# A change to a kernel

A Trainium2 kernel in Tile. Each change is traced through the code before it is run; then its result is given, and at the end why.

## The reference

~~~python
import numpy as np
import jax
import jax.numpy as jnp
def _softmax(x, axis=-1):
    return jax.nn.softmax(x, axis=axis)
def _gelu(x):
    return jax.nn.gelu(x, approximate=True)
def _silu(x):
    return jax.nn.silu(x)
def _sigmoid(x):
    return jax.nn.sigmoid(x)
def _layernorm(x, axis=-1, eps=1e-05):
    m = jnp.mean(x, axis=axis, keepdims=True)
    v = jnp.var(x, axis=axis, keepdims=True)
    return (x - m) / jnp.sqrt(v + eps)
def _scatter_add(tgt, idx, src, axis=0):
    return tgt.at[idx].add(src)
def _segment_sum(src, seg, n):
    return jax.ops.segment_sum(src, seg, n)
kernel_name = 'mk_adaln_d1_jaxref_r8_be4a76'
def setup_inputs(seed: int=0):
    np.random.seed(seed)
    _w = jnp.asarray
    def _L0_attn_setup():
        import jax, jax.numpy as jnp
        import numpy as np
        def _prefix_scan_causal(x, a):
            def combine(c1, c2):
                a1, x1 = c1
                a2, x2 = c2
                return (a2 * a1, a2 * x1 + x2)
            _, h = jax.lax.associative_scan(combine, (a, x), axis=1)
            return h
        key = jax.random.key(seed)
        ks = jax.random.split(key, 4)
        B, S, D = (8, 512, 128)
        scale = 1.0 / np.sqrt(D)
        x = jax.random.normal(ks[0], (B, S, D), dtype=jnp.float32)
        Wg = jax.random.normal(ks[1], (D, D), dtype=jnp.float32) * scale
        Wv = jax.random.normal(ks[2], (D, D), dtype=jnp.float32) * scale
        Wd = jax.random.normal(ks[3], (D, D), dtype=jnp.float32) * scale
        bg = jnp.zeros((D,), jnp.float32)
        bv = jnp.zeros((D,), jnp.float32)
        bd = jnp.full((D,), 1.0, jnp.float32)
        return {'x': x, 'Wg': Wg, 'bg': bg, 'Wv': Wv, 'bv': bv, 'Wd': Wd, 'bd': bd}
    _L0_attn_in = _L0_attn_setup()
    def _L0_ffn_setup():
        import jax, jax.numpy as jnp
        import numpy as np
        D, H, O, E, TOPK = (128, 512, 128, 8, 2)
        B, L = (2, 256)
        ROUTE_SCALE = 1.0
        key = jax.random.key(seed)
        ks = jax.random.split(key, 7)
        gb = float(np.sqrt(6.0 / (E + D)))
        return {'x': jax.random.normal(ks[0], (B, L, D), dtype=jnp.float32), 'gate_w': jax.random.uniform(ks[1], (E, D), jnp.float32, -gb, gb), 'gate_b': jnp.zeros((E,), jnp.float32), 'w1': jax.random.normal(ks[2], (E, D, H), jnp.float32) * 0.02, 'b1': jnp.zeros((E, H), jnp.float32), 'w2': jax.random.normal(ks[3], (E, H, O), jnp.float32) * 0.02, 'b2': jnp.zeros((E, O), jnp.float32)}
    _L0_ffn_in = _L0_ffn_setup()
    _L0_c = _w((lambda *s: np.random.randn(*s).astype(np.float32) * 0.05)(32, 128))
    _L0_wmod = _w((lambda *s: np.random.randn(*s).astype(np.float32) * 0.05)(128, 6 * 128) * 128 ** (-0.5))
    _d = {'L0_attn_x': _L0_attn_in['x'], 'L0_attn_Wg': _L0_attn_in['Wg'], 'L0_attn_bg': _L0_attn_in['bg'], 'L0_attn_Wv': _L0_attn_in['Wv'], 'L0_attn_bv': _L0_attn_in['bv'], 'L0_attn_Wd': _L0_attn_in['Wd'], 'L0_attn_bd': _L0_attn_in['bd'], 'L0_ffn_gate_w': _L0_ffn_in['gate_w'], 'L0_ffn_gate_b': _L0_ffn_in['gate_b'], 'L0_ffn_w1': _L0_ffn_in['w1'], 'L0_ffn_b1': _L0_ffn_in['b1'], 'L0_ffn_w2': _L0_ffn_in['w2'], 'L0_ffn_b2': _L0_ffn_in['b2'], 'L0_c': _L0_c, 'L0_wmod': _L0_wmod}
    _x0 = _d['L0_attn_x']
    _d['L0_attn_x'] = jax.random.normal(jax.random.fold_in(jax.random.key(seed), 1), (32, 256, 128), dtype=_x0.dtype)
    del _x0
    return _d
def reference(L0_attn_x, L0_attn_Wg, L0_attn_bg, L0_attn_Wv, L0_attn_bv, L0_attn_Wd, L0_attn_bd, L0_ffn_gate_w, L0_ffn_gate_b, L0_ffn_w1, L0_ffn_b1, L0_ffn_w2, L0_ffn_b2, L0_c, L0_wmod):
    def _L0_attn_ref(x, Wg, bg, Wv, bv, Wd, bd):
        import jax, jax.numpy as jnp
        import numpy as np
        def _prefix_scan_causal(x, a):
            def combine(c1, c2):
                a1, x1 = c1
                a2, x2 = c2
                return (a2 * a1, a2 * x1 + x2)
            _, h = jax.lax.associative_scan(combine, (a, x), axis=1)
            return h
        g = jax.nn.sigmoid(jnp.einsum('bsd,ed->bse', x, Wg) + bg)
        a = jax.nn.sigmoid(jnp.einsum('bsd,ed->bse', x, Wd) + bd)
        v = jnp.einsum('bsd,ed->bse', x, Wv) + bv
        h = _prefix_scan_causal((1.0 - a) * v, a)
        return h * g
    def _L0_ffn_ref(x, gate_w, gate_b, w1, b1, w2, b2):
        import jax, jax.numpy as jnp
        import numpy as np
        D, H, O, E, TOPK = (128, 512, 128, 8, 2)
        B, L = (2, 256)
        ROUTE_SCALE = 1.0
        Bb, Ll, Dd = x.shape
        N = Bb * Ll
        x_flat = x.reshape(N, Dd)
        logits = x_flat @ gate_w.T + gate_b
        probs = jax.nn.softmax(logits * ROUTE_SCALE, axis=-1)
        topk_vals, topk_idx = jax.lax.top_k(probs, TOPK)
        dense_gate = jnp.zeros((N, E), probs.dtype).at[jnp.arange(N)[:, None], topk_idx].set(topk_vals)
        h = jax.nn.relu(jnp.einsum('nd,edh->neh', x_flat, w1) + b1)
        y = jnp.einsum('neh,eho->neo', h, w2) + b2
        out_flat = jnp.einsum('ne,neo->no', dense_gate, y)
        return out_flat.reshape(Bb, Ll, O)
    x = L0_attn_x
    mod = (_silu(L0_c) @ L0_wmod).reshape(L0_c.shape[0], 6, 1, -1)
    sa, ca, ga, sb, cb, gb = (mod[:, 0], mod[:, 1], mod[:, 2], mod[:, 3], mod[:, 4], mod[:, 5])
    ga = (2 * (ga >= 0) - 1) * jnp.maximum(jnp.abs(ga), 0.25)
    gb = (2 * (gb >= 0) - 1) * jnp.maximum(jnp.abs(gb), 0.25)
    h = _layernorm(x, axis=-1) * (1 + ca) + sa
    x = x + ga * _L0_attn_ref(h, L0_attn_Wg, L0_attn_bg, L0_attn_Wv, L0_attn_bv, L0_attn_Wd, L0_attn_bd)
    h = _layernorm(x, axis=-1) * (1 + cb) + sb
    x = x + gb * _L0_ffn_ref(h, L0_ffn_gate_w, L0_ffn_gate_b, L0_ffn_w1, L0_ffn_b1, L0_ffn_w2, L0_ffn_b2)
    return x
_drawn_inputs = setup_inputs
def setup_inputs(seed=0):
    import zlib
    import numpy as np
    out = dict(_drawn_inputs(seed))
    spreads = {'L0_attn_bg': (0.0, 0.8),
     'L0_attn_bv': (0.0, 0.632),
     'L0_attn_bd': (1.0, 0.6),
     'L0_ffn_gate_b': (0.0, 0.8),
     'L0_ffn_b1': (0.0, 0.8),
     'L0_ffn_b2': (0.0, 0.612)}
    factors = {'L0_ffn_gate_w': 3.684, 'L0_ffn_w1': 6.886, 'L0_ffn_w2': 5.409}
    for name, (base, spread) in spreads.items():
        noise = np.random.default_rng([zlib.crc32(name.encode()), seed]).standard_normal(out[name].shape)
        drawn = base * np.exp(spread * noise) if base else spread * noise
        out[name] = jnp.asarray(drawn.astype(out[name].dtype))
    for name, factor in factors.items():
        out[name] = (out[name] * factor).astype(out[name].dtype)
    return out
~~~

## The kernel

This version passes the check below.

~~~python
from contextlib import ExitStack, nullcontext
import concourse.bass as bass
import concourse.tile as tile
from concourse import mybir
from concourse._compat import with_exitstack
from concourse.masks import make_identity
F32 = mybir.dt.float32
F32R = mybir.dt.float32r
BF16 = mybir.dt.bfloat16
I32 = mybir.dt.int32
U32 = mybir.dt.uint32
AF = mybir.ActivationFunctionType
ALU = mybir.AluOpType
AX = mybir.AxisListType
WAIT = mybir.DependencyInfo(mybir.DependencyClass.Sync, mybir.DependencyReason.DATA)
P = 128
T = 4
BLK = 256
TAKE = (2, 3, 4, 5, 6, 7, 8, 10, 12)
CUT = 9
HEAD = "n0|m0 n1|r0 m1 n2|R0 r1 m2 n3|R1 r2 m3 n4|R2 r3 m4 n5"
LATE = 3
XE = 3
EARLY = 3
PW = 3
AHEAD = (0, 200, 300, 400)
BACK = 2
SKIP = 8
HA = 53
YTB = 8
CLAG = 3
HALF = 15
LN1G = {**{s: 1 for s in range(12)}, 12: 2, 14: 2}
@with_exitstack
def adaln_moe(ctx: ExitStack, tc: tile.TileContext, x, Wg, bg, Wv, bv, Wd, bd,
              gate_w, gate_b, w1, b1, w2, b2, c, wmod, out):
    nc = tc.nc
    NB, S, D = x.shape
    E, _, H = w1.shape
    NH = H // P
    N = NB * S
    ST = T * P
    NS = N // ST
    BPS = ST // S
    JB = T // BPS
    K = 2
    CAP = N + BLK
    NJ = BLK // P
    RW = D + 2
    xf = x.rearrange("b s d -> (b s) d")
    of = out.rearrange("b s d -> (b s) d")
    cp = ctx.enter_context(tc.tile_pool(name="cp", bufs=1))
    dp = ctx.enter_context(tc.tile_pool(name="dp", bufs=1, space=bass.MemoryType.DRAM))
    wk = ctx.enter_context(tc.tile_pool(name="wk", bufs=2))
    bk = ctx.enter_context(tc.tile_pool(name="bk", bufs=3))
    psa = ctx.enter_context(tc.tile_pool(name="psa", bufs=1, space=bass.MemoryType.PSUM))
    psb = ctx.enter_context(tc.tile_pool(name="psb", bufs=1, space=bass.MemoryType.PSUM))
    ct = cp.tile([NB, D], F32, name="ct")
    nc.scalar.dma_start(ct, c)
    xa = cp.tile([P, NS, T, D], F32, name="xa")
    def load_x(s):
        nc.sync.dma_start(xa[:, s], xf[s * ST:(s + 1) * ST].rearrange("(t p) d -> p t d", p=P))
    load_x(0)
    wm = cp.tile([P, 6 * D], F32, name="wm")
    nc.sync.dma_start(wm, wmod)
    rows = cp.tile([P, D], F32, name="rows")
    nc.vector.memset(rows, 0.0)
    for i, b in enumerate((bg, bv, bd)):
        nc.scalar.dma_start(rows[i:i + 1, :], b.rearrange("(o d) -> o d", o=1))
    wls = cp.tile([P, 3, D], F32, name="wls")
    for i, w in enumerate((Wg, Wv, Wd)):
        nc.sync.dma_start(wls[:, i], w)
    nc.sync.dma_start(rows[3:3 + E * NH, :], b1.rearrange("e (k p) -> (e k) p", p=P))
    nc.sync.dma_start(rows[3 + E * NH:3 + E * NH + E, :], gate_w)
    gbb = cp.tile([P, E], F32, name="gbb")
    b2r = cp.tile([E, D], F32, name="b2r")
    for s in range(1, XE):
        load_x(s)
    ident = cp.tile([P, P], F32, name="ident")
    with tc.high_priority():
        make_identity(nc, ident)
    nc.gpsimd.dma_start(gbb, gate_b.partition_broadcast(P))
    nc.gpsimd.dma_start(b2r, b2)
    ones_f = cp.tile([P, P], F32, name="ones_f")
    nc.vector.memset(ones_f, 1.0)
    ones_b = cp.tile([P, P], BF16, name="ones_b")
    nc.vector.memset(ones_b, 1.0)
    tri = cp.tile([P, P], BF16, name="tri")
    nc.gpsimd.affine_select(tri, ones_b, pattern=[[1, P]], compare_op=ALU.is_gt, fill=0.0, base=0, channel_multiplier=-1)
    ones_r = cp.tile([2, P], F32R, name="ones_r")
    nc.vector.tensor_copy(ones_r, ones_f[0:2, :])
    def iota_f(name, n, step):
        ti = cp.tile([P, n], I32, name=name + "i")
        nc.gpsimd.iota(ti, pattern=[[step, n]], base=0, channel_multiplier=0)
        tf = cp.tile([P, n], F32, name=name)
        nc.vector.tensor_copy(tf, ti)
        return tf
    iota8 = iota_f("iota8", E, 1)
    capc = iota_f("capc", E, CAP)
    def full(s):
        return max(0, -((E * (BLK - 1) - K * (s + 1) * ST) // BLK))
    def touched(s):
        return (K * (s + 1) * ST + E * (BLK - 1)) // BLK
    CLS = [CUT] + list(range(TAKE[-1], NS))
    NC = len(CLS)
    CB = CAP // BLK
    iop_i = cp.tile([P, 1], I32, name="iop_i")
    nc.gpsimd.iota(iop_i, pattern=[[1, 1]], base=0, channel_multiplier=1)
    iop = cp.tile([P, 1], F32, name="iop")
    nc.vector.tensor_copy(iop, iop_i)
    ecb = cp.tile([P, NC, E], F32, name="ecb")
    estep = cp.tile([P, NC, E], F32, name="estep")
    nc.vector.memset(estep, 1.0)
    nc.vector.memset(estep[:, :, E - 1:], float(1 - E))
    nc.vector.memset(estep[:, NC - 1, E - 1:], 0.0)
    for q in range(NC):
        nc.vector.tensor_scalar(ecb[:, q], capc, 1.0 / BLK, None, op0=ALU.mult)
    dst = cp.tile([P, NS * T, K], I32, name="dst")
    nc.gpsimd.iota(dst, pattern=[[P, NS * T], [N, K]], base=0, channel_multiplier=1)
    RSQ = 8.0 / 3.0
    with tc.high_priority():
        th = cp.tile([NB, D], F32, name="th")
        nc.scalar.activation(th, ct, AF.Tanh, scale=0.5)
        sl = cp.tile([NB, D], F32, name="sl")
        nc.vector.scalar_tensor_tensor(sl, th, 1.0, ct, op0=ALU.add, op1=ALU.mult)
        pt = psa.tile([P, 512], F32, tag="pq", name="ptsl")
        nc.tensor.transpose(pt[:, :NB], sl, ident[:NB, :NB])
        sT = cp.tile([P, NB], F32, name="sT")
        nc.vector.tensor_scalar(sT, pt[:, :NB], 0.5, None, op0=ALU.mult)
        pm = psa.tile([P, 512], F32, tag="pq", name="pm")
        for j in range(5):
            nc.tensor.matmul(pm[:, j * NB:(j + 1) * NB], wm[:, j * D:(j + 1) * D], sT, start=True, stop=True)
        sa = cp.tile([P, NB], F32, name="sa")
        nc.vector.tensor_copy(sa, pm[:, 0:NB])
        ca = cp.tile([P, NB], F32, name="ca")
        nc.vector.tensor_scalar(ca, pm[:, NB:2 * NB], 1.0, 1.0 / RSQ, op0=ALU.add, op1=ALU.mult)
        sb = cp.tile([P, NB], F32, name="sb")
        nc.vector.tensor_copy(sb, pm[:, 3 * NB:4 * NB])
        cb = cp.tile([P, NB], F32, name="cb")
        nc.vector.tensor_scalar(cb, pm[:, 4 * NB:5 * NB], 1.0, 1.0 / RSQ, op0=ALU.add, op1=ALU.mult)
        def guarded(dst_ap, src, shape, scale, name):
            g = cp.tile(shape[:1] + [3] + shape[1:], F32, name=name)
            nc.vector.tensor_scalar(g[:, 0], src, 0.0, None, op0=ALU.max)
            nc.vector.tensor_scalar(g[:, 2], src, 0.0, -1.0, op0=ALU.min, op1=ALU.mult)
            nc.vector.scalar_tensor_tensor(g[:, 0], g[:, 0], 0.25, g[:, 2], op0=ALU.max, op1=ALU.max)
            nc.vector.tensor_scalar(g[:, 1], src, 0.0, 2.0 * scale, op0=ALU.is_ge, op1=ALU.mult)
            nc.vector.scalar_tensor_tensor(dst_ap, g[:, 1], -scale, g[:, 0], op0=ALU.add, op1=ALU.mult)
        gq = cp.tile([P, NB], F32, name="gq")
        guarded(gq, pm[:, 2 * NB:3 * NB], [P, NB], 0.25, "gm")
        ngq = cp.tile([P, NB], F32, name="ngq")
        nc.vector.tensor_scalar(ngq, gq, -1.0, None, op0=ALU.mult)
    with tc.high_priority():
        pt = psa.tile([P, 512], F32, tag="pt", name="ptw")
        for i in range(3):
            nc.tensor.transpose(pt[:, i * D:(i + 1) * D], wls[:, i], ident)
        wT = cp.tile([P, 3, D], F32, name="wT")
        nc.vector.tensor_copy(wT.rearrange("p a d -> p (a d)"), pt[:, :3 * D])
        pt = psa.tile([P, 512], F32, tag="pz", name="ptrows", bufs=2)
        nc.tensor.transpose(pt[:, :P], rows, ident)
        cols = cp.tile([P, P], F32, name="cols")
        nc.vector.tensor_copy(cols, pt[:, :P])
        hb = cp.tile([P, 3], F32, name="hb")
        nc.vector.tensor_scalar(hb, cols[:, 0:3], 0.5, None, op0=ALU.mult)
    bvc = cols[:, 1:2]
    gwT = cols[:, 3 + E * NH:3 + E * NH + E]
    O_B1 = 2 * H
    WW = 2 * H + NH
    wd = dp.tile([E, P, WW], F32, name="wd")
    wr = cp.tile([P, E, H], F32, name="wr")
    b2w = cp.tile([K, E, D], F32R, name="b2w")
    b2s = cp.tile([E, 2, D], F32R, name="b2s")
    N3 = 3 * NB
    mr3 = cp.tile([N3, D], BF16, name="mr3")
    sel = cp.tile([N3, NB], BF16, name="sel")
    def late_constants():
        nc.vector.tensor_copy(b2s[:, 0], b2r)
        nc.vector.tensor_tensor(b2s[:, 1], b2r, b2s[:, 0], op=ALU.subtract)
        for h in range(2):
            nc.sync.dma_start(b2w[h:h + 1].bitcast(F32), b2s[:, h].bitcast(F32))
        sT3 = cp.tile([P, 3, NB], F32, name="sT3")
        nc.vector.tensor_copy(sT3, sT.unsqueeze(1).to_broadcast([P, 3, NB]))
        pr = psa.tile([P, 512], F32, tag="pq", name="pr")
        nc.tensor.matmul(pr[:N3, :D], sT3.rearrange("p a b -> p (a b)"), wm[:, 5 * D:], start=True, stop=True)
        mr = cp.tile([N3, D], F32, name="mr")
        guarded(mr, pr[:N3, :D], [N3, D], 1.0, "gr")
        nc.vector.tensor_copy(mr3, mr)
        for i in (1, 2, 2):
            w = slice(i * NB, (i + 1) * NB)
            nc.vector.tensor_tensor(mr[w], mr[w], mr3[w], op=ALU.subtract)
            nc.vector.tensor_copy(mr3[w], mr[w])
        nc.vector.tensor_tensor(sel, ident[:N3, 0:NB], ident[:N3, NB:2 * NB], op=ALU.add)
        nc.vector.tensor_tensor(sel, sel, ident[:N3, 2 * NB:N3], op=ALU.add)
    def stage(e):
        w1s = bk.tile([P, H], F32, tag="hh", name=f"w1s{e}")
        nc.sync.dma_start(w1s, w1[e])
        wh = bk.tile([P, WW], F32, tag="ww", name=f"wh{e}", bufs=5)
        nc.scalar.activation(wh[:, :H].bitcast(F32R), w1s, AF.Copy)
        nc.gpsimd.tensor_tensor(wh[:, H:2 * H].bitcast(F32R), w1s, wh[:, :H], op=ALU.subtract)
        nc.gpsimd.tensor_copy(wh[:, O_B1:], cols[:, 3 + e * NH:3 + (e + 1) * NH])
        nc.sync.dma_start(wd[e], wh)
    reg = dp.tile([E * CAP + BLK, RW], F32, name="reg")
    yd = dp.tile([K * N, D], F32, name="yd")
    base = cp.tile([P, E], F32, name="base0")
    nc.vector.tensor_copy(base, capc)
    done = cp.tile([P, E], F32, name="done0")
    nc.vector.memset(done, 0.0)
    pad = cp.tile([P, NJ, RW], F32, name="pad")
    nc.vector.memset(pad, 0.0)
    padi = cp.tile([P, NJ], I32, name="padi")
    nc.gpsimd.iota(padi, pattern=[[P, NJ]], base=K * N, channel_multiplier=1)
    nc.vector.tensor_copy(pad[:, :, D + 1].bitcast(I32), padi)
    def into_reg(ins, group):
        for g in ("scat", "fill", "rows"):
            tc.declare_no_dep(ins, group=g, reason="rows of other pairs")
        tc.add_to_no_dep_group(group, ins)
    f = nc.sync.dma_start(reg[E * CAP:E * CAP + BLK].rearrange("(t p) d -> p t d", p=P), pad)
    tc.add_to_no_dep_group("fill", f.ins)
    mh = cp.tile([P, T, 1], F32, name="mh")
    nc.vector.memset(mh, -0.5)
    def stats(mv, src, name):
        n = src.shape[1]
        st = wk.tile([P, T, 6], F32, tag=f"st{name[0]}", name=f"st{name}")
        for j in range(n):
            nc.vector.bn_stats(st[:, j], src[:, j])
        for j in range(n):
            nc.vector.bn_aggr(mv[:, j], st[:, j])
    def rsqrt(mv, name, s):
        n = mv.shape[1]
        def t1(nm, dt=F32):
            return wk.tile([P, n, 1], dt, tag=f"{nm}{name[0]}{n}", name=f"{nm}{name}")
        v, y, r = t1("nv"), t1("ny"), t1("nr")
        if s < PW:
            nc.vector.tensor_scalar(v, mv[:, :, 1:2], 1e-5, RSQ ** -2, op0=ALU.add, op1=ALU.mult)
            nc.gpsimd.tensor_tensor(y, v, mh[:, :n], op=ALU.pow)
        else:
            t = t1("nt")
            nc.vector.tensor_scalar(v, mv[:, :, 1:2], 1e-5, None, op0=ALU.add)
            nc.vector.tensor_scalar(y.bitcast(I32), v.bitcast(I32), 1, None, op0=ALU.logical_shift_right)
            nc.vector.tensor_scalar(y.bitcast(I32), y.bitcast(I32), -1.0, float(0x5f3759df), op0=ALU.mult, op1=ALU.add)
            nc.vector.tensor_tensor(t, y, y, op=ALU.mult)
            nc.vector.tensor_tensor(t, t, v, op=ALU.mult)
            nc.vector.scalar_tensor_tensor(t, t, -10.0 / 3.0, t, op0=ALU.add, op1=ALU.mult)
            nc.vector.scalar_tensor_tensor(y, t, 5.0, y, op0=ALU.add, op1=ALU.mult)
            nc.vector.tensor_tensor(t, y, y, op=ALU.mult)
            nc.vector.scalar_tensor_tensor(t, t, -0.5 * RSQ ** -2, v, op0=ALU.mult, op1=ALU.mult)
            nc.vector.scalar_tensor_tensor(y, t, 1.5, y, op0=ALU.add, op1=ALU.mult)
        nc.vector.scalar_tensor_tensor(r, mv[:, :, 0:1], -1.0, y, op0=ALU.mult, op1=ALU.mult)
        return y, r
    ln1 = {}
    def a_norm(s):
        g = LN1G.get(s, 0)
        if g:
            mv = wk.tile([P, g * T, 2], F32, tag=f"mva{g}", name=f"mva{s}")
            for i in range(g):
                stats(mv[:, i * T:(i + 1) * T], xa[:, s + i], f"a{s + i}")
            y, r = rsqrt(mv, f"a{s}", s)
            for i in range(g):
                ln1[s + i] = (y[:, i * T:(i + 1) * T], r[:, i * T:(i + 1) * T])
        y, r = ln1[s]
        xn = wk.tile([P, T, D], F32, tag="xn", name=f"xn{s}")
        for j in range(T):
            last = nc.scalar.activation(xn[:, j], xa[:, s, j], AF.Identity, scale=y[:, j], bias=r[:, j])
        return dict(s=s, xn=xn, last=last)
    def early(s, tag, name, bufs=1):
        if s < EARLY:
            return psb.tile([P, ST], F32, tag=tag, name=name, bufs=bufs)
        return psa.tile([P, ST], F32, tag="pt", name=name)
    def a_mix(a):
        s, xn = a["s"], a["xn"]
        px = early(s, "p1", f"px{s}", 2)
        for j in range(T):
            nc.tensor.transpose(px[:, j * P:(j + 1) * P], xn[:, j], ident)
        h1 = wk.tile([P, ST], F32, tag="h1", name=f"h1{s}")
        for q in range(BPS):
            b = s * BPS + q
            nc.scalar.activation(h1[:, q * S:(q + 1) * S], px[:, q * S:(q + 1) * S], AF.Identity,
                                 scale=ca[:, b:b + 1], bias=sa[:, b:b + 1])
        pz = []
        for i in (2, 1, 0):
            z = psa.tile([P, ST], F32, tag="pz", name=f"pz{s}_{i}", bufs=2)
            nc.tensor.matmul(z, wT[:, i], h1, start=True, stop=True)
            pz.append(z)
            if i == 2:
                ta = wk.tile([P, ST], F32, tag="ta", name=f"ta{s}")
                nc.scalar.activation(ta, z, AF.Tanh, scale=0.5, bias=hb[:, 2:3])
                aa = wk.tile([P, ST], F32, tag="aa", name=f"aa{s}")
                nc.scalar.activation(aa, ta, AF.Copy, scale=0.5, bias=0.5)
                for q in range(BPS):
                    w = slice(q * S, (q + 1) * S)
                    b = s * BPS + q
                    nc.vector.tensor_scalar(ta[:, w], ta[:, w], ngq[:, b:b + 1], gq[:, b:b + 1], op0=ALU.mult, op1=ALU.add)
            elif i == 1:
                nc.vector.scalar_tensor_tensor(ta, z, bvc, ta, op0=ALU.add, op1=ALU.mult)
            else:
                tg = wk.tile([P, ST], F32, tag="tg", name=f"tg{s}")
                a["last"] = nc.scalar.activation(tg, z, AF.Tanh, scale=0.5, bias=hb[:, 0:1])
        hs = wk.tile([P, ST], F32, tag="hs", name=f"hs{s}")
        for q in range(BPS):
            z = slice(q * S, (q + 1) * S)
            nc.vector.tensor_tensor_scan(hs[:, z], aa[:, z], ta[:, z], 0.0, op0=ALU.mult, op1=ALU.add)
        nc.vector.scalar_tensor_tensor(hs, tg, 1.0, hs, op0=ALU.add, op1=ALU.mult)
        a["og"] = hs
    def a_res(a):
        s, og = a["s"], a["og"]
        xt = xa[:, s]
        po = early(s, "pbx", f"po{s}")
        for j in range(T):
            nc.tensor.transpose(po[:, j * P:(j + 1) * P], og[:, j * P:(j + 1) * P], ident)
        xm = xt.rearrange("p t d -> p (t d)")
        nc.vector.tensor_tensor(xm, po, xm, op=ALU.add)
        mv = wk.tile([P, T, 2], F32, tag="mvb", name=f"mvb{s}")
        stats(mv, xt, f"b{s}")
        y, r = rsqrt(mv, f"b{s}", s)
        xn = wk.tile([P, T, D], F32, tag="xm", name=f"xm{s}")
        for j in range(T):
            a["last"] = nc.scalar.activation(xn[:, j], xt[:, j], AF.Identity, scale=y[:, j], bias=r[:, j])
        a["xn"] = xn
    def a_route(a, base):
        s, xn = a["s"], a["xn"]
        ph = early(s, "pby", f"ph{s}")
        for j in range(T):
            nc.tensor.transpose(ph[:, j * P:(j + 1) * P], xn[:, j], ident)
        hT = wk.tile([P, ST], F32, tag="hT", name=f"hT{s}")
        for q in range(BPS):
            b = s * BPS + q
            nc.scalar.activation(hT[:, q * S:(q + 1) * S], ph[:, q * S:(q + 1) * S], AF.Identity,
                                 scale=cb[:, b:b + 1], bias=sb[:, b:b + 1])
        pl = psa.tile([P, 512], F32, tag="pq", name=f"pl{s}")
        for j in range(T):
            nc.tensor.matmul(pl[:, j * E:(j + 1) * E], hT[:, j * P:(j + 1) * P], gwT, start=True, stop=True)
        pb = psa.tile([P, ST], F32, tag="pt", name=f"pb{s}")
        for j in range(T):
            nc.tensor.transpose(pb[:, j * P:(j + 1) * P], hT[:, j * P:(j + 1) * P], ident)
        rw = wk.tile([P, T, K, RW], F32, tag="rw", name=f"rw{s}", bufs=3)
        a["last"] = nc.scalar.activation(rw[:, :, :, 0:D], pb.rearrange("p (t d) -> p t d", d=D).unsqueeze(2).to_broadcast([P, T, K, D]), AF.Copy)
        lg = wk.tile([P, T, E], F32, tag="lg", name=f"lg{s}")
        nc.vector.tensor_tensor(lg, pl[:, :T * E].rearrange("p (t e) -> p t e", e=E),
                                gbb.unsqueeze(1).to_broadcast([P, T, E]), op=ALU.add)
        m8 = wk.tile([P, T, E], F32, tag="m8", name=f"m8{s}")
        i8 = wk.tile([P, T, E], U32, tag="i8", name=f"i8{s}")
        for j in range(T):
            nc.vector.max(m8[:, j], lg[:, j])
        for j in range(T):
            nc.vector.max_index(i8[:, j], m8[:, j], lg[:, j])
        idf = wk.tile([P, T, K], F32, tag="idf", name=f"idf{s}")
        nc.vector.tensor_copy(idf, i8[:, :, 0:K])
        oh = wk.tile([P, T, K, E], F32, tag="oh", name=f"oh{s}")
        nc.vector.tensor_tensor(oh, iota8.unsqueeze(1).unsqueeze(1).to_broadcast([P, T, K, E]),
                                idf.unsqueeze(3).to_broadcast([P, T, K, E]), op=ALU.is_equal)
        mk = wk.tile([P, T + 1, E], BF16, tag="mk", name=f"mk{s}")
        nc.vector.memset(mk[:, T], 0.0)
        nc.vector.tensor_tensor(mk[:, :T], oh[:, :, 0], oh[:, :, 1], op=ALU.add)
        nq = (T + 1) * E
        pq = psa.tile([P, 512], F32, tag="pq", name=f"pq{s}")
        nc.tensor.matmul(pq[:, :nq], tri, mk.rearrange("p t e -> p (t e)"), start=True, stop=False)
        for j in range(T):
            nc.tensor.matmul(pq[:, (j + 1) * E:nq].rearrange("p (t e) -> p t e", e=E), ones_b,
                             mk[:, j].unsqueeze(1).to_broadcast([P, T - j, E]), start=False, stop=(j == T - 1))
        d8 = wk.tile([P, T, E], F32, tag="d8", name=f"d8{s}")
        nc.vector.tensor_tensor(d8, m8, m8[:, :, 0:1].to_broadcast([P, T, E]), op=ALU.subtract)
        e8 = wk.tile([P, T, E], F32, tag="e8", name=f"e8{s}")
        nc.scalar.activation(e8, d8, AF.Exp)
        rk = wk.tile([P, T + 1, E], F32, tag="rk", name=f"rk{s}", bufs=3)
        nc.vector.tensor_tensor(rk, pq[:, :nq].rearrange("p (t e) -> p t e", e=E),
                                base.unsqueeze(1).to_broadcast([P, T + 1, E]), op=ALU.add)
        nc.vector.tensor_tensor(oh, oh, rk[:, :T].unsqueeze(2).to_broadcast([P, T, K, E]), op=ALU.mult)
        pf = wk.tile([P, T, K], F32, tag="pf", name=f"pf{s}")
        nc.vector.tensor_reduce(pf, oh, axis=AX.X, op=ALU.add)
        pi = wk.tile([P, T * K], I32, tag="pi", name=f"pi{s}", bufs=3)
        nc.vector.tensor_copy(pi, pf.rearrange("p t k -> p (t k)"))
        sm = wk.tile([P, T], F32, tag="sm", name=f"sm{s}")
        nc.vector.tensor_reduce(sm, e8, axis=AX.X, op=ALU.add)
        rc = wk.tile([P, T], F32, tag="rc", name=f"rc{s}")
        nc.vector.reciprocal(rc, sm)
        nc.vector.tensor_tensor(rw[:, :, :, D], e8[:, :, 0:K], rc.unsqueeze(2).to_broadcast([P, T, K]), op=ALU.mult)
        nc.gpsimd.tensor_copy(rw[:, :, :, D + 1].bitcast(I32), dst[:, s * T:(s + 1) * T])
        def send(j, k):
            w = nc.gpsimd.indirect_dma_start(
                out=reg, out_offset=bass.IndirectOffsetOnAxis(ap=pi[:, j * K + k:j * K + k + 1], axis=0),
                in_=rw[:, j, k], in_offset=None, bounds_check=E * CAP - 1, oob_is_err=False)
            into_reg(w.ins, "scat")
            return w.ins
        sending.extend((s, send, j, k) for j in range(T) for k in range(K))
        return rk[:, T]
    sending = []
    sent = []
    held = []
    def drip(n, behind):
        for _ in range(min(n, len(sending))):
            s, send, j, k = sending.pop(0)
            w = send(j, k)
            tc.add_manual_dep(w, behind.ins.name, WAIT, reason="pace of the rows on their way out")
            sent.append(w)
            if not sending or sending[0][0] != s:
                while held and held[0][0] <= s:
                    blocks.extend(held.pop(0)[1])
    def table(i, counts, done, n, last):
        C = len(counts)
        V = C * E
        def t1(shape, name, dt=F32):
            return wk.tile([P] + shape, dt, tag=f"{name}{C}{last}", name=f"{name}{i}")
        ci = t1([C, E], "ci", I32)
        for q, b in enumerate(counts):
            up = BLK - 1 if last or q + 1 < C else 0
            nc.vector.scalar_tensor_tensor(ci[:, q], b, float(up), capc, op0=ALU.add, op1=ALU.subtract)
        nc.vector.tensor_scalar(ci, ci, BLK.bit_length() - 1, None, op0=ALU.logical_shift_right)
        nb = t1([C + 1, E], "nb")
        nc.vector.tensor_copy(nb[:, 0], done)
        nc.vector.tensor_copy(nb[:, 1:], ci)
        if C > 1:
            if not last:
                nc.vector.tensor_tensor(nb[:, 1], nb[:, 1], nb[:, 2], op=ALU.min)
            nc.vector.tensor_tensor(nb[:, 1], nb[:, 1], done, op=ALU.max)
        av = t1([V], "av")
        nc.vector.tensor_tensor(av.rearrange("p (c e) -> p c e", e=E), nb[:, 1:], nb[:, :C], op=ALU.subtract)
        cf = t1([V], "cf")
        nc.vector.tensor_tensor_scan(cf, ones_f[:, :V], av, 0.0, op0=ALU.mult, op1=ALU.add)
        g = t1([V], "g")
        nc.vector.tensor_tensor(g.rearrange("p (c e) -> p c e", e=E), nb[:, 1:], ecb[:, :C], op=ALU.add)
        nc.vector.tensor_tensor(g, g, cf, op=ALU.subtract)
        dg = t1([V], "dgt")
        nc.vector.memset(dg[:, V - 1:], float(E * CB))
        nc.vector.tensor_tensor(dg[:, :V - 1], g[:, 1:], g[:, :V - 1], op=ALU.subtract)
        sc = t1([2, V], "sc")
        sm = t1([2], "smt")
        es = estep[:, NC - C:].rearrange("p c e -> p (c e)")
        nc.vector.scalar_tensor_tensor(sc[:, 0], cf, iop, es, op0=ALU.is_le, op1=ALU.mult, accum_out=sm[:, 0:1])
        nc.vector.scalar_tensor_tensor(sc[:, 1], cf, iop, dg, op0=ALU.is_le, op1=ALU.mult, accum_out=sm[:, 1:2])
        tb = wk.tile([P, 2], I32, tag="tb", name=f"tb{i}", bufs=4)
        nc.vector.tensor_copy(tb[:, 0:1], sm[:, 0:1])
        nc.vector.tensor_scalar(sm[:, 1:2], sm[:, 1:2], iop, done[:, 0:1], op0=ALU.add, op1=ALU.add)
        nc.vector.tensor_scalar(tb[:, 1:2], sm[:, 1:2], float(E * CB), float(BLK), op0=ALU.min, op1=ALU.mult)
        if last:
            return tb, None
        nd = wk.tile([P, E], F32, tag="done", name=f"done{i}")
        nc.vector.tensor_tensor(g, av, cf, op=ALU.subtract)
        nc.vector.tensor_scalar(g, g, float(n), 0.0, op0=ALU.add, op1=ALU.max)
        nc.vector.tensor_tensor(g, g, av, op=ALU.min)
        nc.vector.tensor_tensor(nd, g[:, :E], done, op=ALU.add)
        for q in range(1, C):
            nc.vector.tensor_tensor(nd, nd, g[:, q * E:(q + 1) * E], op=ALU.add)
        return tb, nd
    def fills(base):
        fi = wk.tile([1, E], I32, tag="fi", name="fi")
        nc.vector.tensor_copy(fi, base[0:1, :])
        for e in range(E):
            r = nc.sync.value_load(fi[0:1, e:e + 1], min_val=e * CAP, max_val=e * CAP + N)
            w = nc.sync.dma_start(reg[bass.ds(r, BLK)].rearrange("(t p) d -> p t d", p=P), pad)
            into_reg(w.ins, "fill")
    loaded = []
    def b_load(n, tb, i):
        with tc.issue_after(loaded[-1].ins) if loaded else nullcontext():
            e = nc.sync.value_load(tb[i:i + 1, 0:1], min_val=0, max_val=E - 1)
            r = nc.sync.value_load(tb[i:i + 1, 1:2], min_val=0, max_val=E * CAP)
        xr = bk.tile([P, NJ, RW], F32, tag="xr", name=f"xr{n}", bufs=YTB + 6)
        w = nc.sync.dma_start(xr, reg[bass.ds(r, BLK)].rearrange("(t p) d -> p t d", p=P))
        tc.add_to_no_dep_group("rows", w.ins)
        for x in sent[-2 * K * T:]:
            tc.add_manual_dep(w.ins, x.name, WAIT, reason="its rows")
        ww = bk.tile([P, WW], F32, tag="ww", name=f"ww{n}", bufs=5)
        b = dict(n=n, xr=xr, ww=ww, tb=tb, i=i)
        loaded.append(nc.sync.dma_start(ww, wd[bass.ds(e, 1)].rearrange("o p f -> p (o f)")))
        return b
    def b_in(b):
        n, xr = b["n"], b["xr"]
        px = psb.tile([P, 512], F32, tag="pbx", name=f"pbx{n}")[:, :BLK]
        for j in range(NJ):
            nc.tensor.transpose(px[:, j * P:(j + 1) * P], xr[:, j, 0:D], ident)
        xs = bk.tile([P, 2, BLK], F32R, tag="xs", name=f"xs{n}")
        nc.scalar.activation(xs[:, 0], px, AF.Copy)
        nc.vector.tensor_tensor(xs[:, 1], px, xs[:, 0], op=ALU.subtract)
        b["xs"] = xs
    def b_up(b):
        n, xs, ww = b["n"], b["xs"], b["ww"]
        hh = bk.tile([P, NH, BLK], F32, tag="hh", name=f"hh{n}")
        for k0 in range(0, NH, 2):
            p1 = psb.tile([P, 2, BLK], F32, tag="p1", name=f"p1{n}_{k0}", bufs=2)
            for k in (k0, k0 + 1):
                z = p1[:, k - k0]
                hi = ww[:, k * P:(k + 1) * P].bitcast(F32R)
                lo = ww[:, H + k * P:H + (k + 1) * P].bitcast(F32R)
                nc.tensor.matmul(z, hi, xs[:, 0], start=True, stop=False)
                nc.tensor.matmul(z, hi, xs[:, 1], start=False, stop=False)
                nc.tensor.matmul(z, lo, xs[:, 0], start=False, stop=True)
            for k in (k0, k0 + 1):
                bias = ww[:, O_B1 + k:O_B1 + k + 1]
                if k % 4 == 1 and n < HA:
                    nc.vector.tensor_scalar(hh[:, k], p1[:, k - k0], bias, 0.0, op0=ALU.add, op1=ALU.max)
                else:
                    w = nc.scalar.activation(hh[:, k], p1[:, k - k0], AF.Relu, bias=bias)
                    b.setdefault("last", w)
        b["hh"] = hh
    def b_down(b):
        n, xr, hh, i = b["n"], b["xr"], b["hh"], b["i"]
        py = psb.tile([P, 512], F32, tag="pby", name=f"pby{n}")[:, :NJ * D]
        e = nc.tensor.value_load(b["tb"][i:i + 1, 0:1], min_val=0, max_val=E - 1)
        we = wr[:, bass.ds(e, 1), :].rearrange("p o f -> p (o f)")
        b2t = b2w[:, bass.ds(e, 1), :].to_broadcast([2, NJ, D])
        nc.tensor.matmul(py.rearrange("p (j d) -> p j d", d=D), ones_r, b2t, start=True, stop=False)
        for j in range(NJ):
            for k in range(NH):
                nc.tensor.matmul(py[:, j * D:(j + 1) * D], hh[:, k, j * P:(j + 1) * P], we[:, k * D:(k + 1) * D],
                                 start=False, stop=(j == NJ - 1 and k == NH - 1))
        yt = bk.tile([P, NJ, D], F32, tag="yt", name=f"yt{n}", bufs=YTB)
        for j in range(NJ):
            nc.scalar.activation(yt[:, j], py[:, j * D:(j + 1) * D], AF.Copy, scale=xr[:, j, D:D + 1])
        for j in range(NJ):
            w = nc.gpsimd.indirect_dma_start(
                out=yd, out_offset=bass.IndirectOffsetOnAxis(ap=xr[:, j, D + 1:D + 2].bitcast(I32), axis=0),
                in_=yt[:, j], in_offset=None, bounds_check=K * N - 1, oob_is_err=False)
            for g in ("yscat", "yrows"):
                tc.declare_no_dep(w.ins, group=g, reason="rows of other pairs")
            tc.add_to_no_dep_group("yscat", w.ins)
    def c_load(s):
        yk = wk.tile([P, K, T, D], F32, tag="yk", name=f"yk{s}")
        step = JB if s >= HALF else T
        for j0 in range(0, T, step):
            for k in range(K):
                r = k * N + s * ST + j0 * P
                w = nc.sync.dma_start(yk[:, k, j0:j0 + step], yd[r:r + step * P].rearrange("(t p) d -> p t d", p=P))
                tc.add_to_no_dep_group("yrows", w.ins)
        return s, yk, step
    def c_add(s, yk, step):
        gt = psa.tile([P, 512], F32, tag="pq", name=f"gt{s}")[:, :BPS * D].rearrange("p (q d) -> p q d", d=D)
        for q in range(BPS):
            b = s * BPS + q
            nc.tensor.matmul(gt[:, q], sel[:, b:b + 1].to_broadcast([N3, P]), mr3, start=True, stop=True)
        ot = wk.tile([P, T, D], F32, tag="ot", name=f"ot{s}")
        for j0 in range(0, T, step):
            js = slice(j0, j0 + step)
            nc.vector.tensor_tensor(ot[:, js], yk[:, 0, js], yk[:, 1, js], op=ALU.add)
            for q in range(j0 // JB, (j0 + step) // JB):
                jq = slice(q * JB, (q + 1) * JB)
                nc.vector.tensor_tensor(ot[:, jq], ot[:, jq], gt[:, q].unsqueeze(1).to_broadcast([P, JB, D]), op=ALU.mult)
            nc.vector.tensor_tensor(ot[:, js], ot[:, js], xa[:, s, js], op=ALU.add)
            nc.sync.dma_start(of[s * ST + j0 * P:s * ST + (j0 + step) * P].rearrange("(t p) d -> p t d", p=P), ot[:, js])
    blocks = []
    flow = []
    ended = []
    adding = []
    nload = 0
    LOOK = 4
    def b_step():
        nonlocal nload
        i = len(flow)
        while nload < len(blocks) and nload < i + 1 + LOOK:
            tb, q, ends = blocks[nload]
            blocks[nload] = b_load(nload, tb, q)
            blocks[nload]["ends"] = ends
            nload += 1
        b = blocks[i] if i < len(blocks) else None
        flow.append(b)
        if b:
            b_in(b)
        if i >= 1 and flow[i - 1]:
            b_up(flow[i - 1])
            drip(1 if alive else 2, flow[i - 1]["last"])
        if i >= 2 and flow[i - 2]:
            b_down(flow[i - 2])
            ended.extend(flow[i - 2]["ends"])
        if len(adding) >= CLAG or (adding and not ended and i >= len(blocks)):
            c_add(*adding.pop(0))
        if ended:
            adding.append(c_load(ended.pop(0)))
    slot = 0
    alive = True
    def between():
        nonlocal slot
        slot += 1
        if slot % SKIP and len(blocks) - len(flow) > BACK:
            b_step()
    counts = []
    st = {}
    def late():
        for s in range(XE, NS):
            load_x(s)
        for e in range(E):
            nc.sync.dma_start(wr[:, e].rearrange("p (k o) -> p k o", o=D), w2[e].rearrange("(k p) o -> p k o", p=P))
    steps = [[("nmrR".index(w[0]), int(w[1:])) for w in part.split()] for part in HEAD.split("|")]
    done_ = {x for part in steps for x in part}
    for t in range(NS + 3):
        fs = [(i, t - i) for i in range(4)]
        fs = [(f, s) for f, s in fs if 0 <= s < NS and (f, s) not in done_]
        if fs:
            steps.append(fs)
    for t, todo in enumerate(steps):
        def step3(s):
            nonlocal base, done
            with tc.high_priority(AHEAD[3] * (s >= EARLY)):
                base = a_route(st[s], base)
                if s in CLS:
                    b = cp.tile([P, E], F32, name=f"cnt{s}")
                    nc.vector.tensor_copy(b, base)
                    base = b
                    counts.append(b)
                nb = len(blocks) + sum(len(x) for _, x in held)
                if s in TAKE:
                    n = full(s) - nb
                    tb, done = table(s, counts[:1] * (s > CUT) + [base], done, n, False)
                    held.append((s, [(tb, q, []) for q in range(n)]))
                elif s == NS - 1:
                    n = touched(s) - nb
                    tb, done = table(NS, counts, done, n, True)
                    fills(base)
                    rest = [(tb, q, []) for q in range(n)]
                    held.append((s, rest))
                    z = 0
                    for c in CLS:
                        u = max(E, touched(c) - nb) if c == CUT else touched(c) - nb
                        rest[u - 1][2].extend(range(z, c + 1))
                        z = c + 1
        def step2(s):
            with tc.high_priority(AHEAD[2] * (s >= EARLY)):
                a_res(st[s])
        def step1(s):
            with tc.high_priority(AHEAD[1] * (s >= EARLY)):
                a_mix(st[s])
        def step0(s):
            with tc.high_priority(AHEAD[0] * (s >= EARLY)):
                st[s] = a_norm(s)
        for i, s in todo:
            (step0, step1, step2, step3)[i](s)
            drip(2 if t < len(steps) - NS or len(sending) > K * T else 1, st[s]["last"])
            between()
        if t == 0:
            for e in range(E):
                stage(e)
            late()
        if t == LATE:
            late_constants()
    alive = False
    while len(flow) < len(blocks) + 2 or ended or adding:
        b_step()
    assert not sending and not held
_INS = ['L0_attn_x', 'L0_attn_Wg', 'L0_attn_bg', 'L0_attn_Wv', 'L0_attn_bv', 'L0_attn_Wd', 'L0_attn_bd',
        'L0_ffn_gate_w', 'L0_ffn_gate_b', 'L0_ffn_w1', 'L0_ffn_b1', 'L0_ffn_w2', 'L0_ffn_b2', 'L0_c', 'L0_wmod']
_OUTS = [((32, 256, 128), 'float32')]
def kernel(**inputs):
    import numpy as _np
    import concourse.bacc as _bacc
    import concourse.tile as _tile
    from concourse import mybir as _mybir
    from concourse.bass_utils import run_bass_kernel_spmd as _run
    nc = _bacc.Bacc("TRN2", target_bir_lowering=False, num_devices=1)
    arrays, args = {}, []
    for name in _INS:
        a = _np.ascontiguousarray(inputs[name])
        arrays[f"in_{name}_dram"] = a
        args.append(nc.dram_tensor(f"in_{name}_dram", a.shape, _mybir.dt.from_np(a.dtype), kind="ExternalInput").ap())
    for i, (shape, dtype) in enumerate(_OUTS):
        dt = _mybir.dt.from_np(_np.dtype(dtype))
        args.append(nc.dram_tensor(f"out_{i}_dram", shape, dt, kind="ExternalOutput").ap())
    with _tile.TileContext(nc, schedule_with_timeline_sim=True) as tc:
        adaln_moe(tc, *args)
    r = _run(nc, [arrays], core_ids=[0])
    got = tuple(r.results[0][f"out_{i}_dram"] for i in range(len(_OUTS)))
    return got[0]
~~~

## The check

Each version is built for the chip and then run in the instruction-level simulator with its race detector on. The run must end, and the outputs must be finite and agree with the reference within bounds. A version can fail by a data race, a semaphore race, a deadlock, NaN or inf, wrong values, a read of memory that it has not written, or a refusal by the build. The simulator fills memory that was never written with NaN and refuses most reads of bytes that still belong to an earlier tile. Tile gives a tile its slot at its first write; tiles of one tag take their slots in the order in which the code first writes them, while other ready work may be reordered; a deadlock over slots is found when the kernel is built.

## Change 1, to the kernel above

~~~diff
--- before.py
+++ after.py
@@ -25,7 +25,6 @@
 PW = 3
 AHEAD = (0, 200, 300, 400)
 BACK = 2
-SKIP = 8
 HA = 53
 YTB = 8
 CLAG = 3
@@ -562,13 +561,7 @@
             c_add(*adding.pop(0))
         if ended:
             adding.append(c_load(ended.pop(0)))
-    slot = 0
     alive = True
-    def between():
-        nonlocal slot
-        slot += 1
-        if slot % SKIP and len(blocks) - len(flow) > BACK:
-            b_step()
     counts = []
     st = {}
     def late():
@@ -620,8 +613,10 @@
                 st[s] = a_norm(s)
         for i, s in todo:
             (step0, step1, step2, step3)[i](s)
-            drip(2 if t < len(steps) - NS or len(sending) > K * T else 1, st[s]["last"])
-            between()
+            block = len(blocks) - len(flow) > BACK
+            drip((1 if block else 2) + (len(sending) > K * T + T), st[s]["last"])
+            if block:
+                b_step()
         if t == 0:
             for e in range(E):
                 stage(e)
~~~

### Trace

1. The diff, hunk by hunk.
   - Hunk 1 deletes the constant `SKIP = 8`. No buffer is touched.
   - Hunk 2 deletes `slot` and `between()`. `b_step()` is called from the loop instead, with tags pbx, p1, pby, xr, ww, xs, hh, yt.
   - Hunk 3 evaluates `block` before the drip, sends `(1 if block else 2) + (len(sending) > 12)` rows, then calls `b_step()` if `block`. This moves the `reg` scatters, the moment at which `held` enters `blocks`, and the length of `flow`.

2. Names: `SKIP`, `slot` and `between` have no other use in the printed code. `block` is a new local bool, distinct from the list `blocks`. `alive` is still assigned before its use in `b_step`. No engine operand is new, so legality and space do not move.

3. Schedule of pieces. `HEAD` gives steps 0 to 5, ending with "R2 r3 m4 n5". The loop over t then adds steps 6 to 18: n6 m5 r4 R3, and so on to n15 m14 r13 R12, then m15 r14 R13, then r15 R14, then R15. Each R adds K*T = 8 sends. `full(s)` is 4s-3 for the tiles taken: 5, 9, 13, 17, 21, 25, 29 for s = 2..8, 37 for 10, 45 for 12. The last table has `touched(15)` = 18424//256 = 71, so 26 more blocks are held under tile 15.

4. First trips. In steps 3, 4 and 5 `block` is false and two sends go per piece, so each tile's 8 sends are gone by the step's end. At n5 the drip releases 5 blocks, but `block` was taken earlier and is false. Step 6: flow becomes 1, 2, 3 at n6, m5, r4; at R3 5-3 = 2 is not above BACK, and sending is 6. Step 7: sends 4, 2, 0, releasing 9 blocks at r5; R4 gives flow 4, sending 6 (one by the loop, one by `b_up`'s drip).

5. Do the rows reach `reg` before a block reads it? `b_load` waits on `sent[-2 * K * T:]`, the last 16 sends. The first load, at n6, has 24 sends behind it and names tiles 1 and 2. The old pacing had 24 sends by the first load too, at n7, when tile 2's last send had just left, so the window held the same 16. Later loads in step 7 name one send of tile 4, all 8 of tile 3 and 7 of tile 2, while the first load already named all of tile 2. At most 8 or so sends lie between loads, so no new hole appears here.

6. Can `rw` (bufs=3) deadlock? A send of tile s-3 waiting on `a_route(s)`'s `last` would form a cycle. Every piece sends at least two (one or two directly, plus one in `b_step`), so 8 go per four-piece step. Before R15 the backlog is 11: 3 of tile 13 and 8 of tile 14. Tile 12 is entirely sent, so the slot of `rw12` can be freed. This closes.

7. Middle trips, as flow / blocks / sending after R:
   - Step 8: 8 / 13 / 6. Step 9: 12 / 17 / 6. Step 10: 16 / 21 / 6. Step 11: 20 / 25 / 6. Step 12: 24 / 29 / 6.
   - Step 13: flow 25, 26, 27, then R10 sees 29-27 = 2, false: 27 / 29 / 6.
   - Step 14: false three times, r12's drip releases 37, R11 steps: 28 / 37 / 6.
   - Step 15: 32 / 37 / 6.

8. Last trips.
   - Step 16: m15 gives flow 33, sending 4; r14 gives 34, sending 2; R13 makes 10, the two sends of tile 12 leave, blocks become 45, flow 35, sending 8.
   - Step 17: r15 gives 36, sending 6; R14 makes 14 > 12, drip 2 then 1: flow 37, sending 11.
   - Step 18: R15 makes 19; 45-37 = 8, drip 2, then `b_step` drips 1: flow 38, sending 16.

9. Tail: does the drip finish before the flow reaches block 45? `alive` is false, so each `b_step` sends 2 after `b_up`. The 16 sends need eight steps, i = 38 to 45. Inside `b_step` the choice `b = blocks[i] if i < len(blocks) else None` comes before `drip(1 if alive else 2, flow[i - 1]["last"])`. At i = 45, `len(blocks)` is still 45, since 14 sends have gone by i = 44. So `flow.append(b)` records None. Then `b_up(flow[44])` runs, the drip empties `sending`, and the 26 held blocks enter `blocks`, making 71.

10. Consequence: at i = 46 the code takes `blocks[46]`. The load loop still loads block 45, but `flow[45]` is None, so `if i >= 1 and flow[i - 1]` and `if i >= 2 and flow[i - 2]` skip it. No later line returns to index 45. The assert `not sending and not held` holds, so the build does not stop.

11. Calibration with the old pacing: the same hand run ends with flow 36 and sending 16 (slot 64 skipped by SKIP). The tail then drips at i = 36 to 43, releasing at 43, so i = 45 finds block 45. The old margin was one step, and the new pacing is two blocks further on.

12. What does block 45 carry? It is the first of the last table, hence a block with at least one real pair. Its `ends` list is empty, because the first end is at `rest[u - 1]` with u = max(8, 47-45) = 8. So every `c_load` and `c_add` still occurs. The `yd` rows of its pairs are written only by its own `indirect_dma_start` in `b_down`; nothing initialises `yd`. `c_load` reads them as the NaN fill. `yd` is one bufs=1 tile with no earlier owner, so a refusal for stale bytes is less likely than NaN.

13. Weighing: the scatter window and `rw` slots close. The skipped block is decided in Python by the counts, on every schedule and for any data. The forecast is that the kernel builds and runs to the end, and NaN stands in the output rows of block 45's pairs.

Verdict before the run: it produces NaN or inf (chance of passing: 5 in 100).

### Result

The version produced NaN or inf.

~~~text
NonfiniteError: yd_182 has 1024 nan elements, 1.5625%
~~~

## Trying a fix

Step 9 found it. The message's 1024 NaN elements of `yd_182` are eight 128-wide rows, 1.5625% of one 65536-element `c_load` read, left unwritten by skipped block 45. The tail must empty `sending` before i = 45; its own drip count does that without touching the new pacing.

~~~diff
--- before.py
+++ after.py
@@ -554,5 +554,5 @@
         if i >= 1 and flow[i - 1]:
             b_up(flow[i - 1])
-            drip(1 if alive else 2, flow[i - 1]["last"])
+            drip(1 if alive else 3, flow[i - 1]["last"])
         if i >= 2 and flow[i - 2]:
             b_down(flow[i - 2])
~~~

Sixteen sends at three per trip leave in six trips, i = 38 to 43, so the 26 blocks are released at 43, loaded from i = 44 and block 45 is taken at i = 45. The load of block 44 has 118 sends behind it and that of block 45 has 128, so the windows of 16 still overlap. No slot count changes. The remaining risk is a hidden race or a miscounted backlog; one trip of margin weighs against the latter. Chance of passing: 88 in 100.

The patched version passed the check.

The run confirms the count: releasing at i = 43 lets block 45 be taken, and no hidden race showed; the patched version was not run on a chip. The patch cures the fault for these sizes. It gives up the wider spacing of the tail's last sends. `b_step` still chooses `b` before its `drip` and records None while `held` waits, so loading and choosing after the drip, or waiting on `held`, is another place to mend; neither was run.

## Why change 1 failed

The rule, from the code: `flow` grows by one entry in each `b_step`, None included, so a block released after its index has passed is never processed. The last drip must therefore come before the trip that chooses the first held block. Nothing enforces that order. Before the change only the pacing protected it, with the release at i = 43 and one step to spare. A chip would be harmed too: those `yd` rows would hold whatever DRAM held, and `ot` takes them in.

The trace in hindsight. The forecast was right, by the real cause. Step 9 decided it, resting on steps 7 and 8, whose counts recompute exactly (38 / 45 / 16). The patched version changes only the tail's drip count and passes, which bears this out.

Step 5 is false in "At most 8 or so sends lie between loads": from the load at n13 to the next at R11 there are 14, before the tail load of block 45 there are 12, and even the first gap is 9. All stay inside the 16-send window, so its finding stands.

Step 6 is false in "Every piece sends at least two" and "8 go per four-piece step": at n6, m5 and r4 `sending` is empty, and only R3 sends 2 in that step. Its backlog of 11 and its finding stand. Step 4's "releasing 9 blocks" gives the new total; 4 are released there. Step 7's "r12's drip releases 37" has the same slip: 8 are released, and 37 is the new total.

Step 11's old figures (flow 36, sending 16, release at 43) recount correctly.

The result settles step 12's doubt: the stop is NaN in `yd`, not a stale-bytes refusal. Step 13's "runs to the end" is not shown by the message.

To carry over. When a change re-paces a trace-time queue that records None for an entry not yet available, count by hand the index at which each release happens against the index that consumes its first entry.
